# Decoder layer: causal self-attention, context attention and gated feed-forward

A Trainium2 kernel in raw Bass, and a series of changes to it. Each change is traced through the code, then its result is given.

The kernel computes one decoder layer for four batches in two phases: `attention_phase` writes normalized rows to `x1_dram`, and `feed_forward_phase` reads them. In the attention phase TensorE, ScalarE, VectorE and GpSimd walk the same numbered slots, 0 to 18 in a first turn and 19 to 82 in each batch turn. In each slot below `end` TensorE issues a score matmul, VectorE takes row maxima and ScalarE takes exponentials, while `PLAN` and `OUTPUT` place projections, transposes and the output product beside them. The operands of the projection, score and output matmuls are split into a `hi` half copied by ScalarE and a `lo` half formed by subtraction, and projections pass through the two banks of `pj`. Counting semaphores, wrapped in `Count` with a fixed number of increments per batch, order the engines and the DMA queue.

## The inputs

The reference program's inputs, by name, type and shape:

~~~text
x: float32 [4, 512, 512]
ctx_1024: float32 [4, 512, 256]
L0_attn_Wq: float32 [512, 512]
L0_attn_bq: float32 [512]
L0_attn_Wk: float32 [512, 512]
L0_attn_bk: float32 [512]
L0_attn_Wv: float32 [512, 512]
L0_attn_bv: float32 [512]
L0_attn_Wo: float32 [512, 512]
L0_attn_bo: float32 [512]
L0_xattn_Wq: float32 [128, 256]
L0_xattn_bq: float32 [128]
L0_xattn_Wk: float32 [128, 256]
L0_xattn_bk: float32 [128]
L0_ffn_w_gate: float32 [2048, 512]
L0_ffn_w_up: float32 [2048, 512]
L0_ffn_w_down: float32 [512, 2048]
~~~

## The kernel

This version passes the check below. Parts that the changes do not touch are left out, as marked.

~~~python
from contextlib import ExitStack
import numpy as np
import concourse.bass as bass
from concourse import mybir
F32 = mybir.dt.float32
F32R = mybir.dt.float32r
ALU = mybir.AluOpType
ACT = mybir.ActivationFunctionType
AX = mybir.AxisListType
P = 128
B, S, E = 4, 512, 512
H, D = 16, 32
CTX, DK = 256, 128
HID = 2048
ST = S // P
KT = E // P
CT = CTX // P
G = H // 4
TILES = 16
PROBS = 4
SLOTS = G * TILES
HT = HID // P
EPS = 1e-5
MASKED = -1e30
LAG = 3
ROW = (3, 2, 0, 1)
SWAP = [i ^ 1 for i in range(32)]
FIRST = TILES + 3
PLAN = {("r", 0): 21, ("v", 2): 22, ("t", 2): 27, ("q", 3): 27, ("k", 3): 31, ("v", 3): 35, ("r", 1): 39,
        ("t", 3): 41, ("q", 4): 47, ("k", 4): 51, ("r", 2): 55, ("v", 4): 56, ("t", 4): 61, ("q", 5): 61,
        ("k", 5): 65, ("r", 3): 69, ("v", 5): 70, ("t", 5): 75, ("q", 6): 75, ("k", 6): 79}
SPLIT_X = (39, 40, 41, 42)
OUTPUT = {73: 0, 75: 1, 77: 2, 79: 3}
def plan(turn):
    if turn == "first":
        return {(kind, g - G): t - SLOTS for (kind, g), t in PLAN.items() if t >= SLOTS and kind != "r"}
    return {(kind, g): t for (kind, g), t in PLAN.items() if turn == "loop" or g < G}
def halves(turn, later):
    keys = [(("q", 1), PLAN["q", G + 1] - SLOTS)] + list(plan("first").items()) + list(plan("loop").items())
    keys = [((kind, g), t + later) for (kind, g), t in keys if kind in "qk" and (turn != "last" or g < G)]
    return [(key, t) for key, t in keys if t in span(turn)]
def span(turn):
    return range(FIRST) if turn == "first" else range(FIRST, FIRST + SLOTS)
class Count:
    def __init__(self, sem, per, base=0):
        self.sem, self.per, self.base = sem, per, base
    def at(self, b, k):
        return b * self.per + (self.base + k)
def passed(eng, b, count):
    if not isinstance(b, int):
        eng.sem_inc(count.sem, 1)
def attention_phase(nc, ctx, d, x1_dram):
    def sb(name, shape, dt=F32):
        return ctx.enter_context(nc.sbuf_tensor(name, shape, dt))
    def sem(name, per=0, base=0):
        return Count(ctx.enter_context(nc.semaphore(name)), per, base)
# ... lines 57 to 59 left out
    wo_lo = sb("wo_lo", [P, KT, E], F32R)
    x_raw = sb("x_raw", [P, KT, S])
    xT_hi = sb("xT_hi", [P, KT, S], F32R)
    xT_lo = sb("xT_lo", [P, KT, S], F32R)
    res = sb("res", [P, ST, E])
    qs = sb("qs", [P, 2, 4, S], F32R)
# ... lines 66 to 92 left out
    mhalf = sb("mhalf", [P, 1])
    def w_stage(c):
        if c < G - 1:
            return pT[:].rearrange("p h n -> p (h n)")[:, 3 * KT * P * c:3 * KT * P * (c + 1)]
        return res[:].rearrange("p s e -> p (s e)")[:, 0:3 * KT * P if c < G else KT * E]
    pj = ctx.enter_context(nc.psum_tensor("pj", [P, 2, S], F32))
    ps = ctx.enter_context(nc.psum_tensor("ps", [P, 2, S], F32))
    pa = ctx.enter_context(nc.psum_tensor("pa", [P, S], F32))
    pb = ctx.enter_context(nc.psum_tensor("pb", [P, S], F32))
    pc = ctx.enter_context(nc.psum_tensor("pc", [P, S], F32))
    pv = ctx.enter_context(nc.psum_tensor("pv", [P, S], F32))
    scratch = nc.dram_tensor("qk_scratch", (4 * P, S), F32, kind="Internal").ap()
    WEIGHTED = [(0, 0, 1, 6), (0, 1, 1, 8), (1, 1, 1, 9), (0, 2, 2, 0), (1, 2, 2, 2), (2, 2, 2, 4), (3, 3, 1, 7)]
    const_in = sem("const_in")
    sp_passed, dve_passed, pool_passed = (sem(f"{n}_passed") for n in ("sp", "dve", "pool"))
    w_in = [sem(f"w_in{c}") for c in range(G + 1)]
    w_hi_done, w_lo_done = sem("w_hi_done"), sem("w_lo_done")
    x_in = sem("x_in", 16, 16)
    xhi_done = sem("xhi_done", KT, KT)
    xlo_done = sem("xlo_done", KT, KT)
    pj_full = sem("pj_full", len(PLAN), 10)
    pj_moved = sem("pj_moved", len(PLAN), 10)
    swap_done = sem("swap_done", 2 * G, 2)
    sin_done = sem("sin_done", 2 * G, 2)
# ... lines 117 to 140 left out
    x1_done = sem("x1_done", ST)
    x1_stored = sem("x1_stored", 16, 16)
    half_done = sem("half_done")
    before = [("q", 0), ("k", 0), ("v", 0), ("t", 0), ("q", 1)] + list(plan("first"))
    USES = {turn: {key: n for n, key in enumerate(plan(turn))} | {key: n - len(before) for n, key in enumerate(before)}
            for turn in ("loop", "last")}
    USES["first"] = USES["loop"]
    def wait_moved(eng, b, turn, kind, g):
        eng.wait_ge(pj_moved.sem, pj_moved.at(b, USES[turn][kind, g] + 1))
    block = ctx.enter_context(nc.Block())
    @block.sync
    def _(sp):
        sp.dma_start(x_raw[:], d["xT"][0:P, :]).then_inc(x_in.sem, 16)
        sp.dma_start(w_stage(0), d["w_qkv"][0:P, :]).then_inc(w_in[0].sem, 16)
        for dst, name in ((bcol, "bcol"), (cos, "cos"), (sin, "sin"), (ident, "ident"), (mask, "mask")):
            sp.dma_start(dst[:], d[name]).then_inc(const_in.sem, 16)
        for g in range(1, G):
            sp.dma_start(w_stage(g), d["w_qkv"][g * P:(g + 1) * P, :]).then_inc(w_in[g].sem, 16)
        sp.dma_start(bo[:], d["bo"]).then_inc(const_in.sem, 16)
        sp.wait_ge(w_hi_done.sem, G)
        sp.wait_ge(w_lo_done.sem, G)
        sp.dma_start(w_stage(G), d["wo"]).then_inc(w_in[G].sem, 16)
        def stack(b, g):
            for u in range(2):
                m = 2 * (g - 1) + u
                rows = 2 * u * P
                if g and not u:
                    sp.wait_ge(stacked.sem, stacked.at(b, 128 * (g - 1)))
                    passed(sp, b, sp_passed)
                sp.wait_ge(qkhi_done.sem, qkhi_done.at(b, m + 1))
                sp.dma_start(scratch[rows // 2:rows // 2 + P, :], qk_hi[:, u, :].bitcast(F32)).then_inc(stored.sem, 16)
                sp.wait_ge(qklo_done.sem, qklo_done.at(b, m + 1))
                sp.dma_start(scratch[2 * P + u * P:3 * P + u * P, :], qk_lo[:, u, :].bitcast(F32)).then_inc(stored.sem, 16)
                sp.wait_ge(stored.sem, stored.at(b, 32 * (m + 1)))
                passed(sp, b, sp_passed)
                if g >= 2:
                    sp.wait_ge(s_done.sem, s_done.at(b, TILES * (g - 1)))
                for j in range(4):
                    lo = j // 2 if u == 0 else j % 2
                    src = scratch[2 * P * lo + u * P:2 * P * lo + u * P + P, :]
                    dst = qs if u == 0 else ks
                    sp.dma_start(dst[D * j:D * j + D, g % 2, :, :].bitcast(F32),
                                 src.rearrange("(r d) s -> d r s", d=D)).then_inc(stacked.sem, 16)
        def turn(b, kind):
            stack(b, 2)
            if kind == "loop":
                sp.wait_ge(xhi_done.sem, xhi_done.at(b, 0))
                passed(sp, b, sp_passed)
                sp.wait_ge(xlo_done.sem, xlo_done.at(b, 0))
                passed(sp, b, sp_passed)
                sp.dma_start(x_raw[:], d["xT"][bass.ts(b + 1, P), :]).then_inc(x_in.sem, 16)
            sp.wait_ge(x1_stored.sem, x1_stored.at(b, 0))
            passed(sp, b, sp_passed)
            sp.dma_start(res[:], d["x"][bass.ts(b, P), :]).then_inc(res_in.sem, 16)
            for g in range(3, G + 2 if kind == "loop" else G):
                stack(b, g)
            sp.wait_ge(x1_done.sem, x1_done.at(b, ST))
            passed(sp, b, sp_passed)
            sp.dma_start(x1_dram[bass.ts(b, P), :], res[:]).then_inc(x1_stored.sem, 16)
        sp.sem_inc(x1_stored.sem, 16)
        stack(0, 0)
        stack(0, 1)
        sp.wait_ge(w_hi_done.sem, G + 1)
        sp.wait_ge(w_lo_done.sem, G + 1)
        with sp.Fori(0, B - 1) as b:
            turn(b, "loop")
        turn(B - 1, "last")
        sp.wait_ge(x1_stored.sem, x1_stored.at(B - 1, 16))
    @block.tensor
    def _(pe):
        def open_pj(b, turn, key):
            n = USES[turn][key]
            if n >= 2 - len(before):
                pe.wait_ge(pj_moved.sem, pj_moved.at(b, n - 1))
            return n % 2
        def close(mm, count):
            mm.then_inc(count.sem, 1)
        def projection(b, turn, kind, g, k):
            if k == 0:
                open_pj(b, turn, (kind, g))
                if kind == "q" and g in (0, G):
                    pe.wait_ge(xhi_done.sem, xhi_done.at(b, 0 if g < G else KT))
                    pe.wait_ge(xlo_done.sem, xlo_done.at(b, 0 if g < G else KT))
            bank = USES[turn][kind, g] % 2
            tile = 3 * (g % G) + "qkv".index(kind)
            for part, (w, x) in enumerate(((w_hi, xT_hi), (w_lo, xT_hi), (w_hi, xT_lo))):
                mm = pe.matmul(pj[:, bank, :], w[:, tile, k, :], x[:, k, :],
                               start=(part == 0 and k == 0), stop=(part == 2 and k == KT - 1))
            if k == KT - 1:
                close(mm, pj_full)
        def values(b, turn, g):
            bank = open_pj(b, turn, ("t", g))
            wait_moved(pe, b, turn, "v", g)
            for s in range(ST):
                mm = pe.transpose(pj[:, bank, s * P:(s + 1) * P], vT[:, s * P:(s + 1) * P], ident[:])
            close(mm, pj_full)
        def recips(b, turn, g):
            bank = open_pj(b, turn, ("r", g))
            pe.wait_ge(rb_done.sem, rb_done.at(b, g + 1))
            for s in range(ST):
                mm = pe.transpose(pj[:, bank, s * P:(s + 1) * P], rb[:, s, :, :].rearrange("p r d -> p (r d)"), ident[:])
            close(mm, pj_full)
        def scores(b, t):
            g, r, s = t // TILES, t % TILES // ST, ROW[t % ST]
            if t % TILES == 0:
                pe.wait_ge(stacked.sem, stacked.at(b, 128 * g))
            if t >= 2:
                pe.wait_ge(max_done.sem, max_done.at(b, t - 1))
            w = max(2, s + 1) * P
            close(pe.matmul(ps[:, t % 2, 0:w], qs[:, g % 2, r, s * P:(s + 1) * P], ks[:, g % 2, r, 0:w],
                            start=True, stop=True), s_done)
        def transposes(b, t):
            h, s = t // ST, ROW[t % ST]
            pe.wait_ge(exp_done.sem, exp_done.at(b, t + 1))
            if h and s:
                moved = (c_moved, b_moved, a_moved)[s - 1]
                pe.wait_ge(moved.sem, moved.at(b, h))
            for k in range(s + 1):
                dst = (pb, pc, pb, pa)[s]
                c = (k if s else 3) * P
                mm = pe.transpose(dst[:, c:c + P], prob[:, t % PROBS, k * P:(k + 1) * P], ident[:])
            close(mm, t_done)
# ... lines 263 to 274 left out
        def output(b, s, part):
            if part == 0:
                if s == 0:
                    pe.wait_ge(w_hi_done.sem, G + 1)
                    pe.wait_ge(w_lo_done.sem, G + 1)
                    pe.wait_ge(ohi_done.sem, ohi_done.at(b, G))
                    pe.wait_ge(olo_done.sem, olo_done.at(b, G))
                else:
                    pe.wait_ge(z_done.sem, z_done.at(b, s))
            for k in range(KT // 2 * part, KT // 2 * (part + 1)):
                for p, (w, x) in enumerate(((wo_hi, oT_hi), (wo_lo, oT_hi), (wo_hi, oT_lo))):
                    mm = pe.matmul(pv[:], x[:, k, s * P:(s + 1) * P], w[:, k, :],
                                   start=(p == 0 and k == 0), stop=(p == 2 and k == KT - 1))
            if part:
                close(mm, wo_done)
        def slots(b, turn):
            end = SLOTS if turn == "last" else FIRST + SLOTS
            for t in span(turn):
                if t < end:
                    scores(b, t)
                for (kind, g), first in plan(turn).items():
                    if kind in "qkv" and first <= t < first + 4:
                        projection(b, turn, kind, g, t - first)
                    elif kind == "t" and t == first:
                        values(b, turn, g)
                    elif kind == "r" and t == first:
                        recips(b, turn, g)
                if LAG <= t < end + LAG:
                    transposes(b, t - LAG)
                if turn != "first" and t % TILES == 3 and t // TILES <= G:
                    weighted(b, turn, t // TILES - 1)
                if turn != "first":
                    for part in range(2):
                        if t - part in OUTPUT:
                            output(b, OUTPUT[t - part], part)
        def load_wait(c):
            pe.wait_ge(w_hi_done.sem, c)
            pe.wait_ge(w_lo_done.sem, c)
        load_wait(1)
        for kind in "qkv":
# ... lines 315 to 323 left out
        with pe.Fori(0, B - 1) as b:
            slots(b, "loop")
        slots(B - 1, "last")
    @block.scalar
    def _(act):
        def w_half(c):
            act.wait_ge(w_in[c].sem, 16)
            dst = w_hi[:, 3 * c:3 * c + 3, :, :] if c < G else wo_hi[:]
            flat = "p a k m -> p (a k m)" if c < G else "p k m -> p (k m)"
            act.copy(dst.rearrange(flat), w_stage(c)).then_inc(w_hi_done.sem, 1)
        def x_half(b, k, first=False):
            if not first and k == 0:
                n = USES["loop"]["v", G - 1]
                act.wait_ge(pj_full.sem, pj_full.at(b, n + 1))
                act.wait_ge(x_in.sem, x_in.at(b, 16))
            act.copy(xT_hi[:, k, :], x_raw[:, k, :]).then_inc(xhi_done.sem, 1)
        def from_pj(b, turn, kind, g):
            n = USES[turn][kind, g]
            act.wait_ge(pj_full.sem, pj_full.at(b, n + 1))
            src = pj[:, n % 2, :]
            if kind in "qk":
                u = "qk".index(kind)
                m = 2 * (g - 1) + u
                if g:
                    act.wait_ge(swap_done.sem, swap_done.at(b, m - 1))
                    act.wait_ge(cos_done.sem, cos_done.at(b, m - 1))
                ins = act.activation(raw[:, u, :], src, ACT.Identity, bias=bcol[:, 3 * (g % G) + u:3 * (g % G) + u + 1])
            elif kind == "v":
                ins = act.activation(vT[:], src, ACT.Identity, bias=bcol[:, 3 * (g % G) + 2:3 * (g % G) + 3])
            elif kind == "t":
                if g >= 2:
                    act.wait_ge(av_done.sem, av_done.at(b, g - 1))
                ins = act.copy(vg[:, g % 2, :, :].rearrange("p s m -> p (s m)"), src)
            else:
                if g:
                    act.wait_ge(olo_done.sem, olo_done.at(b, g))
                ins = act.copy(o[:], src)
            ins.then_inc(pj_moved.sem, 1)
        def qk_half(b, u, g):
            m = 2 * (g - 1) + u
            act.wait_ge(rot_done.sem, rot_done.at(b, m + 1))
            if g:
                act.wait_ge(stored.sem, stored.at(b, 64 * (g - 1)))
            act.copy(qk_hi[:, u, :], rot[:]).then_inc(qkhi_done.sem, 1)
        def exp(b, t):
            g, i, s = t // TILES, t % TILES, ROW[t % ST]
            w = (s + 1) * P
            act.wait_ge(max_done.sem, max_done.at(b, t + 1))
            act.activation(prob[:, t % PROBS, 0:w], prob[:, t % PROBS, 0:w], ACT.Exp, bias=nmax[:, g % 2, i:i + 1], scale=-1.0,
                           accum_out=rsum[:, g % 2, s, i // ST:i // ST + 1]).then_inc(exp_done.sem, 1)
        def move_a(b, h):
            if h >= 4:
                act.wait_ge(av_done.sem, av_done.at(b, h // 4))
            act.wait_ge(t_done.sem, t_done.at(b, ST * h + 1))
            act.copy(pT[:, h % 4, 0:8 * P].rearrange("p (k u m) -> p u k m", u=2, m=P)[:, 1, :, :],
                     pa[:].rearrange("p (k m) -> p k m", m=P)).then_inc(a_moved.sem, 1)
        def o_half(b, g):
            act.wait_ge(o_done.sem, o_done.at(b, g + 1))
            act.copy(oT_hi[:, g, :], o[:]).then_inc(ohi_done.sem, 1)
        def slots(b, turn):
            end = SLOTS if turn == "last" else FIRST + SLOTS
            for t in span(turn):
                if t < end:
                    exp(b, t)
                if t % ST == 0 and ST <= t < end + ST:
                    move_a(b, t // ST - 1)
                for (kind, g), first in plan(turn).items():
                    if t == first + (3 if kind in "qkv" else 0):
                        from_pj(b, turn, kind, g)
                for (kind, g), first in halves(turn, 6):
                    if t == first:
                        qk_half(b, "qk".index(kind), g)
                for g in range(G):
                    if turn != "first" and t == PLAN["r", g] + 2:
                        o_half(b, g)
                if turn == "loop" and t in SPLIT_X:
                    x_half(b, SPLIT_X.index(t))
        act.wait_ge(x_in.sem, 16)
        for k in range(KT):
            x_half(0, k, True)
        w_half(0)
        act.wait_ge(const_in.sem, 16 * 6)
        for u in range(2):
            from_pj(0, "first", "qk"[u], 0)
        w_half(1)
        qk_half(0, 0, 0)
        from_pj(0, "first", "v", 0)
        qk_half(0, 1, 0)
        from_pj(0, "first", "t", 0)
        from_pj(0, "first", "q", 1)
        for c in range(2, G + 1):
            w_half(c)
        slots(0, "first")
        with act.Fori(0, B - 1) as b:
            slots(b, "loop")
        slots(B - 1, "last")
    @block.vector
    def _(dve):
        def w_half(c):
            dve.wait_ge(w_hi_done.sem, c + 1)
            hi, lo = (w_hi[:, 3 * c:3 * c + 3, :, :], w_lo[:, 3 * c:3 * c + 3, :, :]) if c < G else (wo_hi[:], wo_lo[:])
            flat = "p a k m -> p (a k m)" if c < G else "p k m -> p (k m)"
            dve.tensor_tensor(lo.rearrange(flat), w_stage(c), hi.rearrange(flat).bitcast(F32),
                              ALU.subtract).then_inc(w_lo_done.sem, 1)
        def rotate(b, turn, u, g):
            m = 2 * (g - 1) + u
            wait_moved(dve, b, turn, "qk"[u], g)
            if g or u:
                dve.wait_ge(rot_done.sem, rot_done.at(b, m))
            passed(dve, b, dve_passed)
            dve.stream_shuffle(swp[:], raw[:, u, :], SWAP).then_inc(swap_done.sem, 1)
            dve.wait_ge(swap_done.sem, swap_done.at(b, m + 1))
            dve.tensor_tensor(swp[:], swp[:], sin[:], ALU.mult).then_inc(sin_done.sem, 1)
        def row_max(b, t):
            g, i, s = t // TILES, t % TILES, ROW[t % ST]
            w = (s + 1) * P
            dve.wait_ge(s_done.sem, s_done.at(b, t + 1))
            if t >= PROBS:
                dve.wait_ge(t_done.sem, t_done.at(b, t + 1 - PROBS))
            passed(dve, b, dve_passed)
            dve.tensor_tensor_reduce(prob[:, t % PROBS, 0:w], ps[:, t % 2, 0:w], mask[:, S - w:S], -D ** -0.5, 3e38,
                                     ALU.add, ALU.min, accum_out=nmax[:, g % 2, i:i + 1]).then_inc(max_done.sem, 1)
        def move_b(b, h):
            if h >= 4:
                dve.wait_ge(av_done.sem, av_done.at(b, h // 4))
            dve.wait_ge(t_done.sem, t_done.at(b, ST * h + 3))
            dve.tensor_copy(pT[:, h % 4, 0:8 * P].rearrange("p (k u m) -> p u k m", u=2, m=P)[:, 0, :, :],
                            pb[:].rearrange("p (k m) -> p k m", m=P)).then_inc(b_moved.sem, 1)
        def move_c(b, h):
            dve.wait_ge(t_done.sem, t_done.at(b, ST * h + 4))
            dve.tensor_copy(pT[:, h % 4, 8 * P:10 * P], pc[:, 0:2 * P]).then_inc(c_moved.sem, 1)
        def recips(b, g):
            dve.wait_ge(exp_done.sem, exp_done.at(b, TILES * (g + 1)))
            dve.reciprocal(rrec[:], rsum[:, g % 2, :, :].rearrange("p s r -> p (s r)")).then_inc(rec_done.sem, 1)
            dve.wait_ge(rec_done.sem, rec_done.at(b, g + 1))
            dve.tensor_copy(rb[:], rrec[:].rearrange("p (s r) -> p s r", r=4).unsqueeze(3)
                            .to_broadcast([P, ST, 4, D])).then_inc(rb_done.sem, 1)
        def normalize(b, turn, g):
            dve.wait_ge(av_done.sem, av_done.at(b, g + 1))
            wait_moved(dve, b, turn, "r", g)
            dve.tensor_tensor(o[:], pv[:], o[:], ALU.mult).then_inc(o_done.sem, 1)
        def summed(b, s):
            if s == 0:
                dve.wait_ge(res_done.sem, res_done.at(b, ST))
            dve.wait_ge(wo_done.sem, wo_done.at(b, s + 1))
            dve.tensor_tensor(res[:, s, :], pv[:], res[:, s, :], ALU.add).then_inc(z_done.sem, 1)
        def moments(b, s):
            dve.wait_ge(z_done.sem, z_done.at(b, s + 1))
            dve.bn_stats(stats[:, s, :], res[:, s, :]).then_inc(stats_done.sem, 1)
            dve.wait_ge(stats_done.sem, stats_done.at(b, s + 1))
            passed(dve, b, dve_passed)
            dve.bn_aggr(mv[:, s, :], stats[:, s, :]).then_inc(mv_done.sem, 1)
        def layer_norm(b, s):
            dve.wait_ge(rstd_done.sem, rstd_done.at(b, s + 1))
            dve.tensor_scalar(res[:, s, :], res[:, s, :], mv[:, s, 0:1], rstd[:, s:s + 1],
                              ALU.subtract, ALU.mult).then_inc(x1_done.sem, 1)
        def slots(b, turn):
            end = SLOTS if turn == "last" else FIRST + SLOTS
            for t in span(turn):
                if t < end:
                    row_max(b, t)
                if t % ST == 1 and ST <= t < end + ST:
                    move_b(b, t // ST - 1)
                if t % ST == 2 and ST <= t < end + ST:
                    move_c(b, t // ST - 1)
                if turn != "first" and t % TILES == 3 and t // TILES <= G:
                    recips(b, t // TILES - 1)
                for (kind, g), first in halves(turn, 4):
                    if t == first:
                        rotate(b, turn, "qk".index(kind), g)
                if turn == "first":
                    continue
                for g in range(G):
                    if t == PLAN["r", g] + 1:
                        normalize(b, turn, g)
                if t - 1 in OUTPUT:
                    summed(b, OUTPUT[t - 1])
                if t - 2 in OUTPUT:
                    moments(b, OUTPUT[t - 2])
                if t - 4 in OUTPUT:
                    layer_norm(b, OUTPUT[t - 4])
            if turn != "first":
                layer_norm(b, ST - 1)
        w_half(0)
        dve.wait_ge(const_in.sem, 16 * 6)
        rotate(0, "first", 0, 0)
        rotate(0, "first", 1, 0)
        for c in range(1, G + 1):
            w_half(c)
        slots(0, "first")
        with dve.Fori(0, B - 1) as b:
            slots(b, "loop")
        slots(B - 1, "last")
    @block.gpsimd
    def _(pool):
        def x_half(b, k, first=False):
            pool.wait_ge(xhi_done.sem, k + 1 if first else xhi_done.at(b, k + 1))
            pool.tensor_tensor(xT_lo[:, k, :], x_raw[:, k, :], xT_hi[:, k, :].bitcast(F32),
                               ALU.subtract).then_inc(xlo_done.sem, 1)
        def rotate(b, turn, u, g):
            m = 2 * (g - 1) + u
            wait_moved(pool, b, turn, "qk"[u], g)
            if g or u:
                pool.wait_ge(qklo_done.sem, qklo_done.at(b, m))
            pool.tensor_tensor(rot[:], raw[:, u, :], cos[:], ALU.mult).then_inc(cos_done.sem, 1)
            pool.wait_ge(cos_done.sem, cos_done.at(b, m + 1))
            pool.wait_ge(sin_done.sem, sin_done.at(b, m + 1))
            pool.tensor_tensor(rot[:], rot[:], swp[:], ALU.add).then_inc(rot_done.sem, 1)
            pool.wait_ge(qkhi_done.sem, qkhi_done.at(b, m + 1))
            pool.tensor_tensor(qk_lo[:, u, :], rot[:], qk_hi[:, u, :].bitcast(F32),
                               ALU.subtract).then_inc(qklo_done.sem, 1)
        def o_half(b, g):
            pool.wait_ge(ohi_done.sem, ohi_done.at(b, g + 1))
            pool.tensor_tensor(oT_lo[:, g, :], o[:], oT_hi[:, g, :].bitcast(F32),
                               ALU.subtract).then_inc(olo_done.sem, 1)
        def residual(b):
            pool.wait_ge(res_in.sem, res_in.at(b, 16))
            for s in range(ST):
                pool.tensor_tensor(res[:, s, :], res[:, s, :], bo[:], ALU.add).then_inc(res_done.sem, 1)
        def root(b, s):
            pool.wait_ge(mv_done.sem, mv_done.at(b, s + 1))
            passed(pool, b, pool_passed)
            pool.tensor_scalar(veps[:, s:s + 1], mv[:, s, 1:2], EPS, None, ALU.add).then_inc(veps_done.sem, 1)
            pool.wait_ge(veps_done.sem, veps_done.at(b, s + 1))
            pool.tensor_tensor(rstd[:, s:s + 1], veps[:, s:s + 1], mhalf[:], ALU.pow).then_inc(rstd_done.sem, 1)
        def slots(b, turn):
            for t in span(turn):
                for (kind, g), first in halves(turn, 4):
                    if t == first:
                        rotate(b, turn, "qk".index(kind), g)
                if turn == "first":
                    continue
                for g in range(G):
                    if t == PLAN["r", g] + 2:
                        o_half(b, g)
                if turn == "loop" and t in SPLIT_X:
                    x_half(b, SPLIT_X.index(t))
                if t == PLAN["q", G]:
                    residual(b)
                if t - 2 in OUTPUT:
                    root(b, OUTPUT[t - 2])
        pool.memset(mhalf[:], -0.5).then_inc(half_done.sem, 1)
        for k in range(KT):
            x_half(0, k, True)
        pool.wait_ge(const_in.sem, 16 * 6)
        rotate(0, "first", 0, 0)
        rotate(0, "first", 1, 0)
        pool.wait_ge(half_done.sem, 1)
        slots(0, "first")
        with pool.Fori(0, B - 1) as b:
            slots(b, "loop")
        slots(B - 1, "last")
NR = 4
BESIDE = {0: [("ctx", 0)], 1: [("qk", 0)], 2: [("e", 0), ("e", 1)], 3: [("e", 2), ("e", 3)],
          4: [("a", 0), ("a", 1)], 5: [("a", 2), ("a", 3)], 6: [("t", 0), ("t", 1)], 7: [("t", 2), ("t", 3)],
          8: [("m", 0)], 9: [("m", 1)], 10: [("m", 2)], 11: [("m", 3)]}
def feed_forward_phase(nc, ctx, d, x1_dram, out):
    def sb(name, shape, dt=F32):
        return ctx.enter_context(nc.sbuf_tensor(name, shape, dt))
    def sem(name, per=0, base=0):
        return Count(ctx.enter_context(nc.semaphore(name)), per, base)
# ... lines 585 to 595 left out
    pbias = sb("pbias", [P, 2])
    qk = sb("cqk", [P, 2, S])
    qk_hi = sb("cqk_hi", [P, 2, S], F32R)
    qk_lo = sb("cqk_lo", [P, 2, S], F32R)
# ... lines 600 to 622 left out
    pg = ctx.enter_context(nc.psum_tensor("pg", [P, S], F32))
    pu = ctx.enter_context(nc.psum_tensor("pu", [P, S], F32))
    pd = ctx.enter_context(nc.psum_tensor("pd", [P, ST, E], F32))
    px = ctx.enter_context(nc.psum_tensor("px", [P, 2, S], F32))
# ... lines 627 to 657 left out
    def _(sp):
        def context(b):
            sp.dma_start(c_raw[:], d["cT"][bass.ts(b + 1, P), :]).then_inc(c_in.sem, 16)
        def features(b):
            sp.dma_start(x[:], x1_dram[bass.ts(b + 1, P), :]).then_inc(x1_in.sem, 16)
        def weights(c):
            sp.dma_start(f_raw[:, c % NR, :], d["w_ffn"][c * P:(c + 1) * P, :]).then_inc(raw_in[c % NR].sem, 16)
        def batch(b, last):
            if not last:
                sp.wait_ge(chi_done.sem, chi_done.at(b, 0))
                passed(sp, b, sp_passed)
                sp.wait_ge(clo_done.sem, clo_done.at(b, 0))
                passed(sp, b, sp_passed)
                context(b)
            sp.wait_ge(ln_done[0].sem, ln_done[0].at(b, 0))
            sp.dma_start(fin[:], x[:]).then_inc(fin_in.sem, 16)
            sp.wait_ge(fin_in.sem, fin_in.at(b, 16))
            passed(sp, b, sp_passed)
            if not last:
                sp.wait_ge(t2lo_done.sem, t2lo_done.at(b, 0))
                passed(sp, b, sp_passed)
                features(b)
            for j in range(HT - NR if last else HT):
                sp.wait_ge(gulo_done.sem, gulo_done.at(b, j + 1))
                passed(sp, b, sp_passed)
                sp.wait_ge(dnlo_done.sem, dnlo_done.at(b, j + 1))
                weights((j + NR) % HT)
            sp.wait_ge(ln_done[1].sem, ln_done[1].at(b, ST))
            sp.dma_start(out[bass.ts(b, P), :], fin[:]).then_inc(out_done.sem, 16)
            sp.wait_ge(out_done.sem, out_done.at(b, 16))
            passed(sp, b, sp_passed)
        sp.dma_start(p_raw[:], d["w_ctx"]).then_inc(const_in.sem, 16)
        sp.dma_start(pbias[:], d["bctx"]).then_inc(const_in.sem, 16)
        sp.dma_start(ident[:], d["ident"]).then_inc(const_in.sem, 16)
        context(-1)
        features(-1)
        for c in range(NR):
            weights(c)
        with sp.Fori(0, B - 1) as b:
            batch(b, False)
        batch(B - 1, True)
    @block.tensor
    def _(pe):
        def close(mm, count):
            mm.then_inc(count.sem, 1)
        def three(dst, n, stationary, moving, first=True, final=True):
            for part, (a, c) in enumerate(((0, 0), (1, 0), (0, 1))):
                for k in range(n):
                    mm = pe.matmul(dst, stationary(k)[a], moving(k)[c], start=(first and part == 0 and k == 0),
                                   stop=(final and part == 2 and k == n - 1))
            return mm
        def transposed(b, full, s, bank, src=x):
            for k in range(KT):
                mm = pe.transpose(px[:, bank, k * P:(k + 1) * P], src[:, s, k * P:(k + 1) * P], ident[:])
            close(mm, full)
        def beside(b, kind, n):
            if kind == "qk":
                pe.wait_ge(clo_done.sem, clo_done.at(b, 1))
                pe.wait_ge(chi_done.sem, chi_done.at(b, 1))
# ... lines 717 to 788 left out
        def batch(b, last):
            for j in range(HT):
                hidden(b, j, 0)
                hidden(b, j, 1)
                if not last:
                    for kind, n in BESIDE.get(j, []):
                        beside(b, kind, n)
                    if j == HT - 1:
                        beside(b, "u", 0)
                if j:
                    down(b, j - 1)
            down(b, HT - 1)
# ... lines 801 to 811 left out
    def _(act):
        def gu_half(b, j):
            act.wait_ge(raw_in[j % NR].sem, raw_in[j % NR].at(b, 16 * (j // NR + 1)))
            if j >= 2:
                act.wait_ge(u_full.sem, u_full.at(b, j - 1))
            act.copy(gu_hi[:, j % 2, :, :, :].rearrange("p u k m -> p (u k m)"),
                     f_raw[:, j % NR, 0:2 * KT * P]).then_inc(guhi_done.sem, 1)
        def dn_half(b, j):
            if j >= 2:
                act.wait_ge(d_full.sem, d_full.at(b, j - 1))
            act.copy(dn_hi[:, j % 2, :], f_raw[:, j % NR, 2 * KT * P:]).then_inc(dnhi_done.sem, 1)
        def t_half(b, full, done, dst, s):
            act.wait_ge(full.sem, full.at(b, s + 1))
            act.copy(dst[:, :, s * P:(s + 1) * P], px[:, s % 2, :].rearrange("p (k m) -> p k m", m=P)).then_inc(done.sem, 1)
        def beside(b, steps):
            for kind, n in steps:
# ... lines 828 to 830 left out
                elif kind == "qk":
                    for u in range(2):
                        act.wait_ge(qk_full.sem, qk_full.at(b, u + 1))
                        act.activation(qk[:, u, :], px[:, u, :], ACT.Identity, bias=pbias[:, u:u + 1]).then_inc(qk_moved.sem, 1)
                    for u in range(2):
                        act.wait_ge(qk_moved.sem, qk_moved.at(b, u + 1))
                        act.copy(qk_hi[:, u, :], qk[:, u, :]).then_inc(qkhi_done.sem, 1)
                elif kind == "e":
                    act.wait_ge(nemax_done.sem, nemax_done.at(b, n + 1))
# ... lines 840 to 845 left out
        def transposed(b):
            for s in range(ST):
                t_half(b, t2_full, t2hi_done, x2T_hi, s)
# ... lines 849 to 879 left out
    def _(dve):
        def gu_half(b, j):
            dve.wait_ge(guhi_done.sem, guhi_done.at(b, j + 1))
            if j >= 2:
                dve.wait_ge(u_full.sem, u_full.at(b, j - 1))
            flat = "p u k m -> p (u k m)"
            dve.tensor_tensor(gu_lo[:, j % 2, :, :, :].rearrange(flat), f_raw[:, j % NR, 0:2 * KT * P],
                              gu_hi[:, j % 2, :, :, :].rearrange(flat).bitcast(F32), ALU.subtract).then_inc(gulo_done.sem, 1)
        def dn_half(b, j):
            dve.wait_ge(dnhi_done.sem, dnhi_done.at(b, j + 1))
            if j >= 2:
                dve.wait_ge(d_full.sem, d_full.at(b, j - 1))
            dve.tensor_tensor(dn_lo[:, j % 2, :], f_raw[:, j % NR, 2 * KT * P:], dn_hi[:, j % 2, :].bitcast(F32),
                              ALU.subtract).then_inc(dnlo_done.sem, 1)
        def t_half(b, hi_done, done, hi, lo, s):
            cols = slice(s * P, (s + 1) * P)
            dve.wait_ge(hi_done.sem, hi_done.at(b, s + 1))
            dve.tensor_tensor(lo[:, :, cols], px[:, s % 2, :].rearrange("p (k m) -> p k m", m=P),
                              hi[:, :, cols].bitcast(F32), ALU.subtract).then_inc(done.sem, 1)
        def summed(b, which, full, src, dst, s, n):
            z, st, m = z_done[which], stats_done[which], mv_done[which]
            dve.wait_ge(full.sem, full.at(b, n))
            dve.tensor_tensor(dst[:, s, :], src, dst[:, s, :], ALU.add).then_inc(z.sem, 1)
            dve.wait_ge(z.sem, z.at(b, s + 1))
            dve.bn_stats(stats[which][:, s, :], dst[:, s, :]).then_inc(st.sem, 1)
            dve.wait_ge(st.sem, st.at(b, s + 1))
            passed(dve, b, dve_passed)
            dve.bn_aggr(mv[which][:, s, :], stats[which][:, s, :]).then_inc(m.sem, 1)
        def normalized(b, which, dst, s):
            dve.wait_ge(rstd_done[which].sem, rstd_done[which].at(b, s + 1))
            dve.tensor_scalar(dst[:, s, :], dst[:, s, :], mv[which][:, s, 0:1], rstd[which][:, s, :],
                              ALU.subtract, ALU.mult).then_inc(ln_done[which].sem, 1)
        def beside(b, steps):
            for kind, n in steps:
# ... lines 914 to 930 left out
        def after(b, steps):
            for kind, n in steps:
                if kind == "m":
                    normalized(b, 0, x, n)
        def transposed(b):
            for s in range(ST):
                t_half(b, t2hi_done, t2lo_done, x2T_hi, x2T_lo, s)
# ... lines 938 to 967 left out
        dve.tensor_tensor(p_lo[:].rearrange(flat), p_raw[:].rearrange(flat), p_hi[:].rearrange(flat).bitcast(F32),
                          ALU.subtract).then_inc(p_lo_done.sem, 1)
        gu_half(0, 0)
        dn_half(0, 0)
# ... lines 972 to 979 left out
    def _(pool):
        def root(b, which, s):
            pool.wait_ge(mv_done[which].sem, mv_done[which].at(b, s + 1))
            passed(pool, b, pool_passed)
            pool.tensor_scalar(veps[which][:, s, :], mv[which][:, s, 1:2], EPS, None, ALU.add).then_inc(veps_done[which].sem, 1)
            pool.wait_ge(veps_done[which].sem, veps_done[which].at(b, s + 1))
            pool.tensor_tensor(rstd[which][:, s, :], veps[which][:, s, :], mhalf[:], ALU.pow).then_inc(rstd_done[which].sem, 1)
        def beside(b, steps):
            for kind, n in steps:
                if kind == "ctx":
                    pool.wait_ge(chi_done.sem, chi_done.at(b, 1))
                    pool.tensor_tensor(c_lo[:].rearrange("p k s -> p (k s)"), c_raw[:].rearrange("p k s -> p (k s)"),
                                       c_hi[:].rearrange("p k s -> p (k s)").bitcast(F32), ALU.subtract).then_inc(clo_done.sem, 1)
                elif kind == "qk":
                    for u in range(2):
                        pool.wait_ge(qkhi_done.sem, qkhi_done.at(b, u + 1))
                        pool.tensor_tensor(qk_lo[:, u, :], qk[:, u, :], qk_hi[:, u, :].bitcast(F32),
                                           ALU.subtract).then_inc(qklo_done.sem, 1)
                elif kind == "m":
                    root(b, 0, n)
        def batch(b, last):
            for j in range(HT):
                pool.wait_ge(ghi_done.sem, ghi_done.at(b, j + 1))
                if j >= 2:
                    pool.wait_ge(d_full.sem, d_full.at(b, j - 1))
                pool.tensor_tensor(g_lo[:, j % 2, :], gated[:], g_hi[:, j % 2, :].bitcast(F32),
                                   ALU.subtract).then_inc(glo_done.sem, 1)
                if not last:
                    beside(b, BESIDE.get(j, []))
            for s in range(ST):
                root(b, 1, s)
        pool.memset(mhalf[:], -0.5).then_inc(half_done.sem, 1)
        pool.wait_ge(half_done.sem, 1)
        for steps in BESIDE.values():
            beside(-1, steps)
        with pool.Fori(0, B - 1) as b:
            batch(b, False)
        batch(B - 1, True)
def layouts(a):
    def tiles(w):
        return w.reshape(-1, P, w.shape[1]).transpose(1, 0, 2)
    pos = np.arange(S, dtype=np.float32)
    theta = np.power(np.float32(10000.0), -np.arange(0, D, 2, dtype=np.float32) / D)
    angle = pos[None, :] * np.tile(np.repeat(theta, 2), 4)[:, None]
    sign = np.tile(np.array([-1.0, 1.0], np.float32), P // 2)[:, None]
# ... lines 1025 to 1045 left out
def decoder_layer(nc, d, out):
    x1_dram = nc.dram_tensor("x1_scratch", (B * P, ST * E), F32, kind="Internal").ap()
    with ExitStack() as ctx:
        attention_phase(nc, ctx, d, x1_dram)
    with ExitStack() as ctx:
        feed_forward_phase(nc, ctx, d, x1_dram, out)
def kernel(**inputs):
# ... lines 1053 to 1056 left out
    for name, a in layouts({k: np.asarray(v) for k, v in inputs.items()}).items():
        a = np.ascontiguousarray(a)
        arrays[f"in_{name}"] = a
        d[name] = nc.dram_tensor(f"in_{name}", a.shape, F32, kind="ExternalInput").ap()
    out = nc.dram_tensor("out", (B * P, ST * E), F32, kind="ExternalOutput").ap()
# ... lines 1062 to 1065 left out
~~~

## The check

Each version is built for the chip and then run in the instruction-level simulator with its race detector on. The run must end, and the outputs must be finite and agree with the reference within bounds. A version can fail by a data race (a PSUM bank conflict among them), a semaphore race, a deadlock, NaN or inf, wrong values, a read of memory that it has not written, or a refusal by the build. The simulator fills memory that was never written with NaN and refuses most reads of bytes that still belong to an earlier tile.

## Change 1, to the kernel above

~~~diff
--- before.py
+++ after.py
@@ -27,10 +27,10 @@
 SWAP = [i ^ 1 for i in range(32)]
 FIRST = TILES + 3
 PLAN = {("r", 0): 21, ("v", 2): 22, ("t", 2): 27, ("q", 3): 27, ("k", 3): 31, ("v", 3): 35, ("r", 1): 39,
-        ("t", 3): 41, ("q", 4): 47, ("k", 4): 51, ("r", 2): 55, ("v", 4): 56, ("t", 4): 61, ("q", 5): 61,
-        ("k", 5): 65, ("r", 3): 69, ("v", 5): 70, ("t", 5): 75, ("q", 6): 75, ("k", 6): 79}
+        ("t", 3): 41, ("q", 4): 44, ("k", 4): 48, ("v", 4): 52, ("r", 2): 56, ("t", 4): 58, ("q", 5): 60,
+        ("k", 5): 64, ("r", 3): 68, ("v", 5): 69, ("t", 5): 74, ("q", 6): 75, ("k", 6): 79}
 SPLIT_X = (39, 40, 41, 42)
-OUTPUT = {73: 0, 75: 1, 77: 2, 79: 3}
+OUTPUT = {71: 0, 73: 1, 75: 2, 77: 3}
 def plan(turn):
     if turn == "first":
         return {(kind, g - G): t - SLOTS for (kind, g), t in PLAN.items() if t >= SLOTS and kind != "r"}
@@ -394,7 +394,7 @@
                     if t == first:
                         qk_half(b, "qk".index(kind), g)
                 for g in range(G):
-                    if turn != "first" and t == PLAN["r", g] + 2:
+                    if turn != "first" and t == PLAN["r", g] + 1:
                         o_half(b, g)
                 if turn == "loop" and t in SPLIT_X:
                     x_half(b, SPLIT_X.index(t))
@@ -462,6 +462,10 @@
             dve.wait_ge(av_done.sem, av_done.at(b, g + 1))
             wait_moved(dve, b, turn, "r", g)
             dve.tensor_tensor(o[:], pv[:], o[:], ALU.mult).then_inc(o_done.sem, 1)
+        def x_half(b, k):
+            dve.wait_ge(xhi_done.sem, xhi_done.at(b, k + 1))
+            dve.tensor_tensor(xT_lo[:, k, :], x_raw[:, k, :], xT_hi[:, k, :].bitcast(F32),
+                              ALU.subtract).then_inc(xlo_done.sem, 1)
         def summed(b, s):
             if s == 0:
                 dve.wait_ge(res_done.sem, res_done.at(b, ST))
@@ -493,6 +497,8 @@
                         rotate(b, turn, "qk".index(kind), g)
                 if turn == "first":
                     continue
+                if turn == "loop" and t - 1 in SPLIT_X[1::2]:
+                    x_half(b, SPLIT_X.index(t - 1))
                 for g in range(G):
                     if t == PLAN["r", g] + 1:
                         normalize(b, turn, g)
@@ -529,6 +535,8 @@
             pool.wait_ge(cos_done.sem, cos_done.at(b, m + 1))
             pool.wait_ge(sin_done.sem, sin_done.at(b, m + 1))
             pool.tensor_tensor(rot[:], rot[:], swp[:], ALU.add).then_inc(rot_done.sem, 1)
+        def qk_half(b, u, g):
+            m = 2 * (g - 1) + u
             pool.wait_ge(qkhi_done.sem, qkhi_done.at(b, m + 1))
             pool.tensor_tensor(qk_lo[:, u, :], rot[:], qk_hi[:, u, :].bitcast(F32),
                                ALU.subtract).then_inc(qklo_done.sem, 1)
@@ -548,26 +556,30 @@
             pool.tensor_tensor(rstd[:, s:s + 1], veps[:, s:s + 1], mhalf[:], ALU.pow).then_inc(rstd_done.sem, 1)
         def slots(b, turn):
             for t in span(turn):
+                if turn != "first" and t - 2 in OUTPUT:
+                    root(b, OUTPUT[t - 2])
                 for (kind, g), first in halves(turn, 4):
                     if t == first:
                         rotate(b, turn, "qk".index(kind), g)
+                for (kind, g), first in halves(turn, 6):
+                    if t == first:
+                        qk_half(b, "qk".index(kind), g)
                 if turn == "first":
                     continue
+                if turn == "loop" and t in SPLIT_X[::2]:
+                    x_half(b, SPLIT_X.index(t))
                 for g in range(G):
-                    if t == PLAN["r", g] + 2:
+                    if t == PLAN["r", g] + 1:
                         o_half(b, g)
-                if turn == "loop" and t in SPLIT_X:
-                    x_half(b, SPLIT_X.index(t))
                 if t == PLAN["q", G]:
                     residual(b)
-                if t - 2 in OUTPUT:
-                    root(b, OUTPUT[t - 2])
         pool.memset(mhalf[:], -0.5).then_inc(half_done.sem, 1)
         for k in range(KT):
             x_half(0, k, True)
         pool.wait_ge(const_in.sem, 16 * 6)
-        rotate(0, "first", 0, 0)
-        rotate(0, "first", 1, 0)
+        for u in range(2):
+            rotate(0, "first", u, 0)
+            qk_half(0, u, 0)
         pool.wait_ge(half_done.sem, 1)
         slots(0, "first")
         with pool.Fori(0, B - 1) as b:
~~~

The change re-times PLAN and OUTPUT, runs `o_half` one slot earlier, splits GpSimd's `qk_half` out of `rotate`, and shares `x_half` between GpSimd and VectorE. Two things are to be checked: whether each `rotate` on GpSimd follows in program order the `qk_half` that raises the `qklo_done` count it awaits, and whether `layer_norm` runs exactly once per `s` in every non-first turn.

In a loop turn `halves(turn, 4)` puts GpSimd's `rotate` at slots 19, 31, 35, 48, 52, 64, 68 and 79, and `halves(turn, 6)` puts `qk_half` at 21, 33, 37, 50, 54, 66, 70 and 81. The first turn has 0, 4, 15 against 2, 6, 17. Rotations stand at least four slots apart, so each `qklo_done` count is raised earlier in the same queue. That place holds.

`OUTPUT` now ends with `77: 3`, so `t - 4 in OUTPUT` matches at 75, 77, 79 and 81, all inside `range(19, 83)`. The call `layer_norm(b, ST - 1)` still stands after the loop, so `s = 3` is processed twice. The second call awaits only `rstd_done.at(b, 4)`, already met for the first. Between them, `row_max` at slot 82 awaits `scores(82)`, which reaches back only to `row_max` at slot 80, and `move_c` awaits `t_done.at(b, 80)`, which reaches no later.

Nothing therefore orders the second read of `res[:, 3, :]` after the first call's write; the Trainium skill's VectorE page says the drain is no such fence. Double normalization and a fifth `x1_done` increment are further faults, but the unordered read in batch 0 comes first.

Verdict: it fails with a data race.

Result: the version failed with a data race.

~~~text
RaceCondition: Single-core race (core 0)
READ(res) without proper synchronization with prior op WRITE(res) which is DVE instruction #264, but this READ is only synchronized with DVE instructions through #260.
Prior Instruction I-3714 : DVE TensorScalarPtr wait:S[rstd_done]>=R[DVE_tmp_3547] out=[dt.float32@res_set+1536:[[2048, 128], [1, 512]]] in=[dt.float32@res_set+1536:[[2048, 128], [1, 512]], dt.float32@mv_set+6:[[8, 128], [1, 1]], dt.float32@rstd_set+3:[[4, 128], [1, 1]]] op0=AluOpType.subtract reverse0=False op1=AluOpType.mult reverse1=False apply_transpose=False is_tensor_scalar_addr=False is_scalar_tensor_tensor=False is_tensor_tensor_scan=False negate_second_output=False  update:S[x1_done]++1
[cut]
~~~

## Change 2, to the kernel above

~~~diff
--- before.py
+++ after.py
@@ -27,10 +27,10 @@
 SWAP = [i ^ 1 for i in range(32)]
 FIRST = TILES + 3
 PLAN = {("r", 0): 21, ("v", 2): 22, ("t", 2): 27, ("q", 3): 27, ("k", 3): 31, ("v", 3): 35, ("r", 1): 39,
-        ("t", 3): 41, ("q", 4): 47, ("k", 4): 51, ("r", 2): 55, ("v", 4): 56, ("t", 4): 61, ("q", 5): 61,
-        ("k", 5): 65, ("r", 3): 69, ("v", 5): 70, ("t", 5): 75, ("q", 6): 75, ("k", 6): 79}
+        ("t", 3): 41, ("q", 4): 47, ("k", 4): 51, ("r", 2): 54, ("v", 4): 55, ("t", 4): 60, ("q", 5): 60,
+        ("k", 5): 64, ("r", 3): 68, ("v", 5): 69, ("t", 5): 74, ("q", 6): 75, ("k", 6): 79}
 SPLIT_X = (39, 40, 41, 42)
-OUTPUT = {73: 0, 75: 1, 77: 2, 79: 3}
+OUTPUT = {71: 0, 73: 1, 75: 2, 77: 3}
 def plan(turn):
     if turn == "first":
         return {(kind, g - G): t - SLOTS for (kind, g), t in PLAN.items() if t >= SLOTS and kind != "r"}
@@ -394,7 +394,7 @@
                     if t == first:
                         qk_half(b, "qk".index(kind), g)
                 for g in range(G):
-                    if turn != "first" and t == PLAN["r", g] + 2:
+                    if turn != "first" and t == PLAN["r", g] + 1:
                         o_half(b, g)
                 if turn == "loop" and t in SPLIT_X:
                     x_half(b, SPLIT_X.index(t))
@@ -502,8 +502,6 @@
                     moments(b, OUTPUT[t - 2])
                 if t - 4 in OUTPUT:
                     layer_norm(b, OUTPUT[t - 4])
-            if turn != "first":
-                layer_norm(b, ST - 1)
         w_half(0)
         dve.wait_ge(const_in.sem, 16 * 6)
         rotate(0, "first", 0, 0)
@@ -548,20 +546,20 @@
             pool.tensor_tensor(rstd[:, s:s + 1], veps[:, s:s + 1], mhalf[:], ALU.pow).then_inc(rstd_done.sem, 1)
         def slots(b, turn):
             for t in span(turn):
+                if turn != "first" and t - 2 in OUTPUT:
+                    root(b, OUTPUT[t - 2])
                 for (kind, g), first in halves(turn, 4):
                     if t == first:
                         rotate(b, turn, "qk".index(kind), g)
                 if turn == "first":
                     continue
-                for g in range(G):
-                    if t == PLAN["r", g] + 2:
-                        o_half(b, g)
                 if turn == "loop" and t in SPLIT_X:
                     x_half(b, SPLIT_X.index(t))
+                for g in range(G):
+                    if t == PLAN["r", g] + 1:
+                        o_half(b, g)
                 if t == PLAN["q", G]:
                     residual(b)
-                if t - 2 in OUTPUT:
-                    root(b, OUTPUT[t - 2])
         pool.memset(mhalf[:], -0.5).then_inc(half_done.sem, 1)
         for k in range(KT):
             x_half(0, k, True)
~~~

The change moves several PLAN and OUTPUT slots earlier, runs `o_half` one slot sooner, puts `root` first in GpSimd's slot, and removes the `layer_norm` call after VectorE's slot loop. Two things are to be checked: whether the slot loop itself reaches `layer_norm` for all four values of `s`, and whether GpSimd's new order lets every `mv_done` and `qkhi_done` wait be met.

The keys of `OUTPUT` are 71, 73, 75 and 77, so `t - 4 in OUTPUT` matches at 75, 77, 79 and 81. `span` gives 19 to 82 in the loop and last turns, so all four calls lie inside and each `s` is normalized once. `x1_done` rises by 4 per batch, the number in `x1_done.at(b, ST)`.

`root` and `moments` share slots 73, 75, 77 and 79. VectorE reaches `moments(3)` after its own `rotate` at 79, whose `rot_done` wait counts the preceding rotation, at slot 68. So GpSimd's `root` ahead of `rotate` at 79 closes no circle. The output product awaits `olo_done.at(b, G)`, raised by `o_half` at slot 69, before the first `root`.

GpSimd's `rotate` also holds its queue until ScalarE's `qk_half` two slots later. ScalarE's `"r"` copies at 54 and 68 await `olo_done` counts 2 and 3, which GpSimd issues at 40 and 55, ahead of the rotations at 51 and 68. Its `o_half` awaits `o_done`, which VectorE raises without GpSimd's held `qk_lo` step. `layer_norm` at 81 awaits `root(3)`, which now stands ahead of the rotation held at 79. So the `mv_done` and `qkhi_done` waits can be met.

Verdict: it passes the check.

Result: the version passed the check.

## Change 3, on top of change 2

~~~diff
--- before.py
+++ after.py
@@ -27,7 +27,7 @@
 SWAP = [i ^ 1 for i in range(32)]
 FIRST = TILES + 3
 PLAN = {("r", 0): 21, ("v", 2): 22, ("t", 2): 27, ("q", 3): 27, ("k", 3): 31, ("v", 3): 35, ("r", 1): 39,
-        ("t", 3): 41, ("q", 4): 47, ("k", 4): 51, ("r", 2): 54, ("v", 4): 55, ("t", 4): 60, ("q", 5): 60,
+        ("t", 3): 41, ("q", 4): 44, ("k", 4): 48, ("v", 4): 52, ("r", 2): 56, ("t", 4): 58, ("q", 5): 60,
         ("k", 5): 64, ("r", 3): 68, ("v", 5): 69, ("t", 5): 74, ("q", 6): 75, ("k", 6): 79}
 SPLIT_X = (39, 40, 41, 42)
 OUTPUT = {71: 0, 73: 1, 75: 2, 77: 3}
@@ -462,6 +462,10 @@
             dve.wait_ge(av_done.sem, av_done.at(b, g + 1))
             wait_moved(dve, b, turn, "r", g)
             dve.tensor_tensor(o[:], pv[:], o[:], ALU.mult).then_inc(o_done.sem, 1)
+        def x_half(b, k):
+            dve.wait_ge(xhi_done.sem, xhi_done.at(b, k + 1))
+            dve.tensor_tensor(xT_lo[:, k, :], x_raw[:, k, :], xT_hi[:, k, :].bitcast(F32),
+                              ALU.subtract).then_inc(xlo_done.sem, 1)
         def summed(b, s):
             if s == 0:
                 dve.wait_ge(res_done.sem, res_done.at(b, ST))
@@ -493,6 +497,8 @@
                         rotate(b, turn, "qk".index(kind), g)
                 if turn == "first":
                     continue
+                if turn == "loop" and t - 1 in SPLIT_X[1::2]:
+                    x_half(b, SPLIT_X.index(t - 1))
                 for g in range(G):
                     if t == PLAN["r", g] + 1:
                         normalize(b, turn, g)
@@ -527,6 +533,8 @@
             pool.wait_ge(cos_done.sem, cos_done.at(b, m + 1))
             pool.wait_ge(sin_done.sem, sin_done.at(b, m + 1))
             pool.tensor_tensor(rot[:], rot[:], swp[:], ALU.add).then_inc(rot_done.sem, 1)
+        def qk_half(b, u, g):
+            m = 2 * (g - 1) + u
             pool.wait_ge(qkhi_done.sem, qkhi_done.at(b, m + 1))
             pool.tensor_tensor(qk_lo[:, u, :], rot[:], qk_hi[:, u, :].bitcast(F32),
                                ALU.subtract).then_inc(qklo_done.sem, 1)
@@ -551,9 +559,12 @@
                 for (kind, g), first in halves(turn, 4):
                     if t == first:
                         rotate(b, turn, "qk".index(kind), g)
+                for (kind, g), first in halves(turn, 6):
+                    if t == first:
+                        qk_half(b, "qk".index(kind), g)
                 if turn == "first":
                     continue
-                if turn == "loop" and t in SPLIT_X:
+                if turn == "loop" and t in SPLIT_X[::2]:
                     x_half(b, SPLIT_X.index(t))
                 for g in range(G):
                     if t == PLAN["r", g] + 1:
@@ -564,8 +575,9 @@
         for k in range(KT):
             x_half(0, k, True)
         pool.wait_ge(const_in.sem, 16 * 6)
-        rotate(0, "first", 0, 0)
-        rotate(0, "first", 1, 0)
+        for u in range(2):
+            rotate(0, "first", u, 0)
+            qk_half(0, u, 0)
         pool.wait_ge(half_done.sem, 1)
         slots(0, "first")
         with pool.Fori(0, B - 1) as b:
~~~

The change re-times and reorders group 4 in PLAN, gives VectorE the odd `x_half` steps, and makes GpSimd's `qk_half` a separate step two slots after `rotate`. Two things are to be checked: whether `rot` keeps its value until `qk_half` has read it with no `qklo_done` wait stuck, and whether `xlo_done`, raised by two engines, covers all of `xT_lo` wherever its count is awaited.

`rot` is a single buffer. GpSimd's `rotate` falls at slots 19, 31, 35, 48, 52, 64, 68 and 79 of a loop turn, and `qk_half` at 21, 33, 37, 50, 54, 66, 70 and 81; the first turn has 0, 4, 15 and 2, 6, 17. No pair crosses a turn's edge, and each `qk_half` precedes the next `rotate`. That `rotate` awaits `qklo_done.at(b, m)`, raised by a `qk_half` that itself awaited `qkhi_done`, so ScalarE's and GpSimd's reads of `rot` are both over. ScalarE's `qk_half` needs only `rot_done` and, for reuse of `qk_hi`, `stored`; neither needs GpSimd's pending `qk_half`.

GpSimd's `x_half` takes indices 0 and 2 at slots 39 and 41, VectorE's takes 1 and 3 at 41 and 43. Each awaits `xhi_done.at(b, k + 1)`, and together they raise `xlo_done` by 4. TensorE awaits `xlo_done.at(b, KT)` at slot 44 before `("q", 4)`, and `("k", 4)` and `("v", 4)` follow it at 48 and 52. The sync queue's `xlo_done.at(b, 0)` likewise needs all four of the previous pass. No partial count is awaited, so the order between the two engines is immaterial.

Verdict: it passes the check.

Result: the version passed the check.

## Change 4, on top of change 3

~~~diff
--- before.py
+++ after.py
@@ -157,9 +157,6 @@
         for g in range(1, G):
             sp.dma_start(w_stage(g), d["w_qkv"][g * P:(g + 1) * P, :]).then_inc(w_in[g].sem, 16)
         sp.dma_start(bo[:], d["bo"]).then_inc(const_in.sem, 16)
-        sp.wait_ge(w_hi_done.sem, G)
-        sp.wait_ge(w_lo_done.sem, G)
-        sp.dma_start(w_stage(G), d["wo"]).then_inc(w_in[G].sem, 16)
         def stack(b, g):
             for u in range(2):
                 m = 2 * (g - 1) + u
@@ -199,6 +196,9 @@
             sp.dma_start(x1_dram[bass.ts(b, P), :], res[:]).then_inc(x1_stored.sem, 16)
         sp.sem_inc(x1_stored.sem, 16)
         stack(0, 0)
+        sp.wait_ge(w_hi_done.sem, G)
+        sp.wait_ge(w_lo_done.sem, G)
+        sp.dma_start(w_stage(G), d["wo"]).then_inc(w_in[G].sem, 16)
         stack(0, 1)
         sp.wait_ge(w_hi_done.sem, G + 1)
         sp.wait_ge(w_lo_done.sem, G + 1)
@@ -218,9 +218,12 @@
         def projection(b, turn, kind, g, k):
             if k == 0:
                 open_pj(b, turn, (kind, g))
-                if kind == "q" and g in (0, G):
-                    pe.wait_ge(xhi_done.sem, xhi_done.at(b, 0 if g < G else KT))
-                    pe.wait_ge(xlo_done.sem, xlo_done.at(b, 0 if g < G else KT))
+                if kind == "q" and g == G:
+                    pe.wait_ge(xhi_done.sem, xhi_done.at(b, KT))
+                    pe.wait_ge(xlo_done.sem, xlo_done.at(b, KT))
+            if kind == "q" and g == 0:
+                pe.wait_ge(xhi_done.sem, k + 1)
+                pe.wait_ge(xlo_done.sem, k + 1)
             bank = USES[turn][kind, g] % 2
             tile = 3 * (g % G) + "qkv".index(kind)
             for part, (w, x) in enumerate(((w_hi, xT_hi), (w_lo, xT_hi), (w_hi, xT_lo))):
@@ -398,10 +401,10 @@
                         o_half(b, g)
                 if turn == "loop" and t in SPLIT_X:
                     x_half(b, SPLIT_X.index(t))
+        w_half(0)
         act.wait_ge(x_in.sem, 16)
         for k in range(KT):
             x_half(0, k, True)
-        w_half(0)
         act.wait_ge(const_in.sem, 16 * 6)
         for u in range(2):
             from_pj(0, "first", "qk"[u], 0)
@@ -462,8 +465,8 @@
             dve.wait_ge(av_done.sem, av_done.at(b, g + 1))
             wait_moved(dve, b, turn, "r", g)
             dve.tensor_tensor(o[:], pv[:], o[:], ALU.mult).then_inc(o_done.sem, 1)
-        def x_half(b, k):
-            dve.wait_ge(xhi_done.sem, xhi_done.at(b, k + 1))
+        def x_half(b, k, first=False):
+            dve.wait_ge(xhi_done.sem, k + 1 if first else xhi_done.at(b, k + 1))
             dve.tensor_tensor(xT_lo[:, k, :], x_raw[:, k, :], xT_hi[:, k, :].bitcast(F32),
                               ALU.subtract).then_inc(xlo_done.sem, 1)
         def summed(b, s):
@@ -509,6 +512,8 @@
                 if t - 4 in OUTPUT:
                     layer_norm(b, OUTPUT[t - 4])
         w_half(0)
+        for k in range(KT):
+            x_half(0, k, True)
         dve.wait_ge(const_in.sem, 16 * 6)
         rotate(0, "first", 0, 0)
         rotate(0, "first", 1, 0)
@@ -520,8 +525,8 @@
         slots(B - 1, "last")
     @block.gpsimd
     def _(pool):
-        def x_half(b, k, first=False):
-            pool.wait_ge(xhi_done.sem, k + 1 if first else xhi_done.at(b, k + 1))
+        def x_half(b, k):
+            pool.wait_ge(xhi_done.sem, xhi_done.at(b, k + 1))
             pool.tensor_tensor(xT_lo[:, k, :], x_raw[:, k, :], xT_hi[:, k, :].bitcast(F32),
                                ALU.subtract).then_inc(xlo_done.sem, 1)
         def rotate(b, turn, u, g):
@@ -572,8 +577,6 @@
                 if t == PLAN["q", G]:
                     residual(b)
         pool.memset(mhalf[:], -0.5).then_inc(half_done.sem, 1)
-        for k in range(KT):
-            x_half(0, k, True)
         pool.wait_ge(const_in.sem, 16 * 6)
         for u in range(2):
             rotate(0, "first", u, 0)
~~~

The change issues the `wo` load after `stack(0, 0)`, puts ScalarE's `w_half(0)` before its `x_half` calls, moves the first `x_half` pass to VectorE, and makes the first q projection wait per `k`. Two things are to be checked: whether `stack(0, 0)` can finish without anything that needs `w_in[G]`, and whether the `k + 1` waits cover every `xT_hi` and `xT_lo` slice read.

`stack(0, 0)` awaits `qkhi_done`, `qklo_done` and its own `stored`. ScalarE issues `qk_half(0, 0, 0)` and `qk_half(0, 1, 0)` ahead of `for c in range(2, G + 1):`, where its wait on `w_in[G]` falls at c = 4. VectorE's two `rotate` calls precede its `w_half(1)` to `w_half(4)`, and GpSimd awaits no weights. The projections need only `load_wait(1)`. So `stack(0, 0)` finishes.

The waits for 4 then show that `w_stage(3)`, which shares `res`, has been read by both engines before `wo` lands there. The load is issued before `stack(0, 1)`, whose ScalarE halves come after `w_half(4)`, so nothing is stuck there either.

ScalarE's first `x_half` pass raises `xhi_done` for k = 0 to 3, and VectorE's raises `xlo_done` in the same order after awaiting `k + 1`. The Trainium skill's PSUM page calls both queues strict FIFO, so a count of `k + 1` covers slices 0 to k. TensorE awaits both counts before the three matmuls of that `k`. By `for kind in "qkv":` the k and v projections come after q has awaited 4.

Verdict: it passes the check.

Result: the version passed the check.

## Change 5, on top of change 3

~~~diff
--- before.py
+++ after.py
@@ -150,16 +150,13 @@
     block = ctx.enter_context(nc.Block())
     @block.sync
     def _(sp):
+        sp.dma_start(w_stage(0), d["w_qkv"][0:P, :]).then_inc(w_in[0].sem, 16)
         sp.dma_start(x_raw[:], d["xT"][0:P, :]).then_inc(x_in.sem, 16)
-        sp.dma_start(w_stage(0), d["w_qkv"][0:P, :]).then_inc(w_in[0].sem, 16)
         for dst, name in ((bcol, "bcol"), (cos, "cos"), (sin, "sin"), (ident, "ident"), (mask, "mask")):
             sp.dma_start(dst[:], d[name]).then_inc(const_in.sem, 16)
         for g in range(1, G):
             sp.dma_start(w_stage(g), d["w_qkv"][g * P:(g + 1) * P, :]).then_inc(w_in[g].sem, 16)
         sp.dma_start(bo[:], d["bo"]).then_inc(const_in.sem, 16)
-        sp.wait_ge(w_hi_done.sem, G)
-        sp.wait_ge(w_lo_done.sem, G)
-        sp.dma_start(w_stage(G), d["wo"]).then_inc(w_in[G].sem, 16)
         def stack(b, g):
             for u in range(2):
                 m = 2 * (g - 1) + u
@@ -199,6 +196,9 @@
             sp.dma_start(x1_dram[bass.ts(b, P), :], res[:]).then_inc(x1_stored.sem, 16)
         sp.sem_inc(x1_stored.sem, 16)
         stack(0, 0)
+        sp.wait_ge(w_hi_done.sem, G)
+        sp.wait_ge(w_lo_done.sem, G)
+        sp.dma_start(w_stage(G), d["wo"]).then_inc(w_in[G].sem, 16)
         stack(0, 1)
         sp.wait_ge(w_hi_done.sem, G + 1)
         sp.wait_ge(w_lo_done.sem, G + 1)
@@ -218,9 +218,12 @@
         def projection(b, turn, kind, g, k):
             if k == 0:
                 open_pj(b, turn, (kind, g))
-                if kind == "q" and g in (0, G):
-                    pe.wait_ge(xhi_done.sem, xhi_done.at(b, 0 if g < G else KT))
-                    pe.wait_ge(xlo_done.sem, xlo_done.at(b, 0 if g < G else KT))
+                if kind == "q" and g == G:
+                    pe.wait_ge(xhi_done.sem, xhi_done.at(b, KT))
+                    pe.wait_ge(xlo_done.sem, xlo_done.at(b, KT))
+            if kind == "q" and g == 0:
+                pe.wait_ge(xhi_done.sem, k + 1)
+                pe.wait_ge(xlo_done.sem, k + 1)
             bank = USES[turn][kind, g] % 2
             tile = 3 * (g % G) + "qkv".index(kind)
             for part, (w, x) in enumerate(((w_hi, xT_hi), (w_lo, xT_hi), (w_hi, xT_lo))):
@@ -398,10 +401,10 @@
                         o_half(b, g)
                 if turn == "loop" and t in SPLIT_X:
                     x_half(b, SPLIT_X.index(t))
+        w_half(0)
         act.wait_ge(x_in.sem, 16)
         for k in range(KT):
             x_half(0, k, True)
-        w_half(0)
         act.wait_ge(const_in.sem, 16 * 6)
         for u in range(2):
             from_pj(0, "first", "qk"[u], 0)
@@ -462,8 +465,8 @@
             dve.wait_ge(av_done.sem, av_done.at(b, g + 1))
             wait_moved(dve, b, turn, "r", g)
             dve.tensor_tensor(o[:], pv[:], o[:], ALU.mult).then_inc(o_done.sem, 1)
-        def x_half(b, k):
-            dve.wait_ge(xhi_done.sem, xhi_done.at(b, k + 1))
+        def x_half(b, k, first=False):
+            dve.wait_ge(xhi_done.sem, k + 1 if first else xhi_done.at(b, k + 1))
             dve.tensor_tensor(xT_lo[:, k, :], x_raw[:, k, :], xT_hi[:, k, :].bitcast(F32),
                               ALU.subtract).then_inc(xlo_done.sem, 1)
         def summed(b, s):
@@ -509,6 +512,8 @@
                 if t - 4 in OUTPUT:
                     layer_norm(b, OUTPUT[t - 4])
         w_half(0)
+        for k in range(KT):
+            x_half(0, k, True)
         dve.wait_ge(const_in.sem, 16 * 6)
         rotate(0, "first", 0, 0)
         rotate(0, "first", 1, 0)
@@ -520,8 +525,8 @@
         slots(B - 1, "last")
     @block.gpsimd
     def _(pool):
-        def x_half(b, k, first=False):
-            pool.wait_ge(xhi_done.sem, k + 1 if first else xhi_done.at(b, k + 1))
+        def x_half(b, k):
+            pool.wait_ge(xhi_done.sem, xhi_done.at(b, k + 1))
             pool.tensor_tensor(xT_lo[:, k, :], x_raw[:, k, :], xT_hi[:, k, :].bitcast(F32),
                                ALU.subtract).then_inc(xlo_done.sem, 1)
         def rotate(b, turn, u, g):
@@ -572,8 +577,6 @@
                 if t == PLAN["q", G]:
                     residual(b)
         pool.memset(mhalf[:], -0.5).then_inc(half_done.sem, 1)
-        for k in range(KT):
-            x_half(0, k, True)
         pool.wait_ge(const_in.sem, 16 * 6)
         for u in range(2):
             rotate(0, "first", u, 0)
~~~

The change loads `w_stage(0)` before `x_raw`, issues the `wo` load after `stack(0, 0)`, reorders the first `w_half` and `x_half` work, and gives VectorE the first `xT_lo` pass. Two things are to be checked: whether every read of `xT_lo` in the first projections follows its `xlo_done` increment, and whether the engines reach `stack(0, 0)`'s increments before any wait on `w_in[G]`.

VectorE alone now makes the first `xT_lo`: `x_half(0, k, True)` awaits `xhi_done` at `k + 1`, subtracts slice k and raises `xlo_done`. The Trainium skill's TensorE page calls the VectorE queue strict FIFO, so a count of `k + 1` stands for slices 0 to k. In `projection`, `pe.wait_ge(xlo_done.sem, k + 1)` precedes the matmul that reads `xT_lo[:, k, :]`. The k and v projections stand after q in `for kind in "qkv":`, when all 4 counts were awaited. Swapping the two loads changes nothing here: `w_stage(0)` lies in `pT` with `w_in[0]`, `x_raw` has `x_in`, and ScalarE awaits each at 16 before reading.

Only ScalarE awaits `w_in[G]`, in `w_half(4)`, the last call of its preamble. Both preamble `qk_half` calls, which raise the `qkhi_done` counts `stack(0, 0)` needs, stand before it. VectorE's rotations precede its `w_half(4)`, and GpSimd's `qk_half` calls need no weights, so `qklo_done` rises too. The sync queue then awaits 4 on both weight counts, which ScalarE and VectorE reach with `w_half(3)`, and issues `wo` ahead of `stack(0, 1)`.

Verdict: it passes the check.

Result: the version passed the check.
